# A change to a kernel

A Trainium2 kernel in raw Bass. Each change is traced through the code before it is run; then its result is given, and at the end why.

## The inputs

From the reference program:

~~~python
kernel_name = 'mk_gnn_preln_d4_gnn_r8_c2b613'
~~~

The reference program's inputs, by name, type and shape:

~~~text
x: float32 [1250, 512]
src: int32 [20000]
dst: int32 [20000]
edge_type_2: int32 [20000]
edge_weight: float32 [20000]
node_vec: float32 [1250]
L0_gnn_basis1: float32 [30, 512, 512]
L0_gnn_att1: float32 [2, 30]
L0_gnn_gate_w1: float32 [2, 512, 1]
L0_gnn_root1: float32 [512, 512]
L0_gnn_bias1: float32 [512]
L0_gnn_basis2: float32 [30, 512, 512]
L0_gnn_att2: float32 [2, 30]
L0_gnn_gate_w2: float32 [2, 512, 1]
L0_gnn_root2: float32 [512, 512]
L0_gnn_bias2: float32 [512]
L1_gnn_W0_1: float32 [512, 512]
L1_gnn_W1_1: float32 [512, 512]
L1_gnn_b1: float32 [512]
L1_gnn_W0_2: float32 [512, 512]
L1_gnn_W1_2: float32 [512, 512]
L1_gnn_b2: float32 [512]
L2_gnn_Ws_self: float32 [3, 512, 512]
L2_gnn_Ws_neigh: float32 [3, 512, 512]
L2_gnn_bs: float32 [3, 512]
L3_gnn_W: float32 [4, 512, 128]
L3_gnn_a: float32 [4, 256]
~~~

## The kernel

This version passes the check below. Parts that the changes do not touch are left out, as marked.

~~~python
from contextlib import ExitStack
import numpy as np
import concourse.bass as bass
from concourse import mybir
F32 = mybir.dt.float32
BF16 = mybir.dt.bfloat16
I32 = mybir.dt.int32
ALU = mybir.AluOpType
ACT = mybir.ActivationFunctionType
AX = mybir.AxisListType
NODES, H, EDGES, HEADS, LAT = 1250, 512, 20000, 4, 128
P = 125
NT = NODES // P
KT = H // 128
EC = EDGES // P
BUCKETS = NT * NT
CAP = 256
SLOTS = BUCKETS * CAP
CHUNKS = SLOTS // 128
BASES = 30
LN_EPS = 1e-5
NEG = -3.0e38
SLOPE = 0.2
RGCN0, RGCN1, CONV0, CONV1, SAGE0, SAGE1, SAGE2, GAT = range(8)
LAYERS = [RGCN0, RGCN1, CONV0, CONV1, SAGE0, SAGE1, SAGE2]
def is_rgcn(l):
    return l in (RGCN0, RGCN1)
def is_conv(l):
    return l in (CONV0, CONV1)
def is_sage(l):
    return l in (SAGE0, SAGE1, SAGE2)
def act_groups(l):
    return 3 if is_rgcn(l) else 1
def vec_groups(l):
    return 0 if l == GAT else 1
def build(nc, a, out):
    ctx = ExitStack()
    with ctx:
        def sb(name, shape, dt=F32):
            return ctx.enter_context(nc.sbuf_tensor(name, shape, dt))
        def sem(name):
            return ctx.enter_context(nc.semaphore(name))
        def scratch(name, shape, dt):
            return nc.dram_tensor(name, shape, dt, kind="Internal").ap()
        table_d = scratch("edge_table", [SLOTS, 4], F32)
        weight_d = scratch("adj_weight", [NT, P, NODES], F32)
        count_d = scratch("adj_count", [P, NT, NODES], BF16)
        typed_d = scratch("adj_typed", [P, 2, NT, NODES], BF16)
        count_rest_d = scratch("count_rest", [P, NT, NODES], BF16)
        typed_rest_d = scratch("typed_rest", [P, 2, NT, NODES], BF16)
        total_d = scratch("count_total", [P, NT, NODES], F32)
        x_d = scratch("x_resid", [3, NODES, H], F32)
        hin_d = scratch("conv_in", [NODES, H], F32)
        rows_d = scratch("gat_rows", [2, 8, NODES], F32)
        big = sb("big", [128, 12500 + NT * H])
        adj = big[:, 0:12500].bitcast(BF16).rearrange("p (r k n) -> p r k n", r=2, k=NT)
        selfs = big[:, 12500:].rearrange("p (t f) -> p t f", t=NT)
        running = big[0:P, 0:BUCKETS * EC].rearrange("p (b c) -> p b c", b=BUCKETS)
        zr = sb("zr", [128, 15360])
        parts = zr[:, :].bitcast(BF16).rearrange("p (r s k f) -> p r s k f", r=2, s=3, k=NT)
        zfull = zr[:, 0:NT * H].rearrange("p (k f) -> p k f", k=NT)
        hot = zr[0:P, 0:8000].bitcast(BF16).rearrange("p (b c) -> p b c", b=BUCKETS)
        basis_ring = zr[:, 8000:8000 + 4096].rearrange("p (n k f) -> p n k f", n=4, k=2)
        rk = zr[:, 12096:15360]
        h_all = sb("h_all", [128, NT, H])
        stage_w = h_all[:, 0:5, :].rearrange("p a b -> p (a b)")[:, 0:2500].rearrange("p (n k c) -> p n k c", n=2, k=NT)
        stage_c = h_all[:, 5:8, :].rearrange("p a b -> p (a b)")[:, 0:1250].bitcast(BF16).rearrange("p (n k c) -> p n k c", n=2, k=NT)
        wts = sb("wts", [128, 3, KT, H])
        hT = sb("hT", [128, 2, KT, P])
        bias = sb("bias", [128, 2, H])
        work = sb("work", [128, 8, H])
        zt = work[:, 0:2]
        xin = work[:, 2:4]
        hin = work[:, 4:6]
        ht_tmp = work[:, 6:8]
        onehots = work[:, :, :].rearrange("p a b -> p (a b)").bitcast(BF16)[:, 0:2 * 6 * 128].rearrange("p (n v c) -> p n v c", n=2, v=6)
        edges = sb("edges", [128, 2240])
        rec = edges[0:P, 0:640].rearrange("p (c f) -> p c f", f=4)
        slot = edges[0:P, 640:800].bitcast(I32)
        table = edges[:, 800:1600].rearrange("p (j f) -> p j f", f=4)
        iota4 = edges[:, 0:256].bitcast(BF16).rearrange("p (c j) -> p c j", j=4)
# ... lines 82 to 92 left out
        rest_row = work[:, :, :].rearrange("p a b -> p (a b)")[0:P, 1024:1024 + NODES].bitcast(BF16).rearrange("p (v c) -> p v c", v=2)
        ident = sb("ident", [128, 128])
        hT_flat = hT[:, :, :, :].rearrange("p a k c -> p (a k c)")
        diag = hT_flat[:, 0:512].rearrange("p (n c) -> p n c", n=4)
        tri = hT_flat[:, 512:640]
        ones_f = hT_flat[:, 640:768]
        rest_slab = hT_flat[0:P, 0:625].bitcast(BF16).rearrange("p (k c) -> p k c", k=NT)
        iota_c = sb("iota_c", [128, 128], BF16)
        ones_bf = sb("ones_bf", [128, EC], BF16)
        att = sb("att", [128, 2, 2 * BASES])
        gate_w = sb("gate_w", [128, 2, KT, 2])
        gates = sb("gates", [128, 2, 2])
        score_w = sb("score_w", [128, KT, 8])
        node_scale = sb("node_scale", [128, NT])
        inv_deg = sb("inv_deg", [128, NT])
        stats = sb("stats", [128, 6])
        mv = sb("mv", [128, 4])
        eps = sb("eps", [128, 1])
        fullest = sb("fullest", [128, 1])
        overflow = sb("overflow", [128, 1], I32)
        ps = ctx.enter_context(nc.psum_tensor("ps", [128, 8, 512], F32))
        const_ready = sem("const_ready")
        edge_in = sem("edge_in")
        dve_step = sem("dve_step")
        pool_step = sem("pool_step")
        totals_ready = sem("totals_ready")
        prefix_ready = sem("prefix_ready")
        slots_ready = sem("slots_ready")
        table_clear = sem("table_clear")
        scattered = sem("scattered")
        overflow_ready = sem("overflow_ready")
        raw_ready = sem("raw_ready")
        raw_step = sem("raw_step")
        chunk_hot = sem("chunk_hot")
        chunk_used = sem("chunk_used")
        row_stored = sem("row_stored")
        rest_in = sem("rest_in")
        rest_used = sem("rest_used")
        rest_out = sem("rest_out")
        rest_degree = sem("rest_degree")
        total_in = sem("total_in")
        table_in = sem("table_in")
        att_in = sem("att_in")
        basis_in = [sem(f"basis_in{n}") for n in range(4)]
# ... lines 137 to 198 left out
        work_flat = work[:, :, :].rearrange("p a b -> p (a b)")
        h_flat = h_all[:, :, :].rearrange("p a b -> p (a b)")
        wts_flat = wts[:, :, :, :].rearrange("p r k f -> p (r k f)")
        def pair_hot(m):
            def view(flat, floats):
                return flat[:, floats].bitcast(BF16).rearrange("p (v c j) -> p v c j", c=128, j=4)
            if m % 3 < 2:
                hots = view(work_flat, slice(1536 * (m % 3), 1536 * (m % 3 + 1)))
                return [hots[:, v] for v in range(6)], hots[:, 0:2], hots[:, 2:6]
            nodes = view(h_flat, slice(8 * H, 9 * H))
            coefs = view(work_flat, slice(3072, 4096))
            return [nodes[:, v] for v in range(2)] + [coefs[:, v] for v in range(4)], nodes, coefs
        def slab(n):
            return big[0:P, 5 * NODES + NODES * (n % 4):5 * NODES + NODES * (n % 4 + 1)]
        bucket = rk[0:P, 1600:1760]
        totals = rk[0:P, 1760:1860]
        before = rk[0:P, 1860:1960]
        rank = rk[0:P, 1960:2120]
        high = rk[0:P, 2120:2280]
        first_stats = rk[0:P, 2280:2280 + 6 * NT].rearrange("p (t v) -> p t v", v=6)
        first_mv = rk[0:P, 2340:2340 + 4 * NT].rearrange("p (t v) -> p t v", v=4)
        hh = zr[:, 0:NT * HEADS * (LAT + 1)].rearrange("p (t h f) -> p t h f", t=NT, h=HEADS)
        z0 = NT * HEADS * (LAT + 1)
        ad_rows = zr[:, z0:z0 + 4 * NODES].rearrange("p (h c) -> p h c", h=HEADS)
        neg_t = zr[:, z0 + 4 * NODES:z0 + 6 * NODES].rearrange("p (n c) -> p n c", n=2)
        attn_t = zr[:, z0 + 6 * NODES:z0 + 8 * NODES].rearrange("p (n c) -> p n c", n=2)
        hT_gat = zr[:, 10360:10360 + H * NT * P // 128].rearrange("p (t k c) -> p t k c", t=NT, k=KT)
        type1_in = zr[0:P, 7680:7680 + 5 * NODES].bitcast(BF16).rearrange("p (k n) -> p k n", k=NT)
        pos_t = h_flat[:, 0:3 * NODES].rearrange("p (n c) -> p n c", n=3)
        total_row = h_flat[0:P, 3 * NODES:4 * NODES]
        head_rows = wts_flat[:, 0:4 * NODES].rearrange("p (n v c) -> p n v c", n=2, v=2)
        top_rows = wts_flat[0:2 * NT, 4 * NODES:4 * NODES + 2 * P].rearrange("p (n c) -> p n c", n=2)
        score_rows = wts[0:8, 1].rearrange("p k f -> p (k f)")[:, 0:NODES]
        neg_vec = work_flat[0:P, 8 * H - NODES:8 * H]
        max_t = edges[0:P, 0:NODES].rearrange("p (k c) -> p k c", k=NT)
        a_both = work[:, 0:2, :]
# ... lines 235 to 240 left out
        def hT_tile(g):
            return hT[:, g % 2] if g < NT * GAT else hT_gat[:, g - NT * GAT]
        TOP_ROWS_AT = 3
        def vector_neg(i):
            return i >= (HEADS - 2) * NT and i % 2 == 1
        def top_bank(h):
            return 3 if h in (1, 2) else 7
        block = ctx.enter_context(nc.Block())
        def overflowed(eng):
            eng.wait_ge(overflow_ready, 1)
            return eng.value_load(overflow[0:1, 0:1], min_val=0, max_val=1)
        def rest_tiles_before(l):
            return NT * sum(not is_conv(m) for m in range(l))
        def rest_before(l):
            n = NT * sum(2 if is_rgcn(m) else 1 if is_sage(m) else 0 for m in range(l))
            return n + (NT if l > SAGE0 else 0)
        def rows(ap2d, t):
            return ap2d[t * P:(t + 1) * P, :]
        def z_before(l, kind):
            return NT * sum(kind(m) for m in range(l))
        def agg_before(l):
            return NT * l
        def splits_before(l):
            return NT * sum(2 if is_rgcn(m) else 1 if is_sage(m) else 0 for m in range(l))
        def loads_before(l):
            return sum(4 if is_rgcn(m) or m == GAT else 3 for m in range(l))
        def wait_tiles(eng, n):
            if n <= NT * GAT:
                eng.wait_ge(zvec_mm, n)
            else:
                eng.wait_ge(zact_mm, z_before(GAT, act_groups) + n - NT * GAT)
        FIRST_BASIS2 = 38
        BEFORE_Z = 16
        EARLY = BEFORE_Z + 3 * (NT - 1)
        TABLE_AT = EARLY - 5
        FIRST_STD = 46
        NBAS = 2 * BASES
        @block.sync
        def _(sp):
            sp.dma_start(rk[0:P, 0:160].bitcast(I32), a["src"].rearrange("(p c) -> p c", p=P)).then_inc(edge_in, 16)
            sp.dma_start(rk[0:P, 160:320].bitcast(I32), a["dst"].rearrange("(p c) -> p c", p=P)).then_inc(edge_in, 16)
            sp.dma_start(rk[0:P, 320:480].bitcast(I32), a["edge_type_2"].rearrange("(p c) -> p c", p=P)).then_inc(edge_in, 16)
            sp.dma_start(rk[0:P, 480:640], a["edge_weight"].rearrange("(p c) -> p c", p=P)).then_inc(edge_in, 16)
            def load_basis2(n):
                b, kh = divmod(n, 2)
                buffers = 4 if n < EARLY else 2
                if n >= buffers:
                    sp.wait_ge(basis2_used, n - buffers + 1)
                sp.dma_start(early_ring[:, n % 4] if n < EARLY else basis2_ring[:, n % 2],
                             a["L0_gnn_basis2"][b].rearrange("(k p) f -> p k f", p=128)[:, 2 * kh:2 * kh + 2, :]
                             ).then_inc(basis2_in[n % 4], 16)
            for n in range(NBAS):
                kh, b = divmod(n, BASES)
                if n == 8:
                    sp.dma_start(h_all[0:P], a["x"].rearrange("(t p) f -> p t f", p=P)).then_inc(first_x_in, 16)
                if n >= 4:
                    sp.wait_ge(basis_used, n - 3)
                sp.dma_start(basis_ring[:, n % 4],
                             a["L0_gnn_basis1"][b].rearrange("(k p) f -> p k f", p=128)[:, 2 * kh:2 * kh + 2, :]
                             ).then_inc(basis_in[n % 4], 16)
                if n == FIRST_BASIS2:
                    sp.wait_ge(slots_ready, 1)
                if FIRST_BASIS2 <= n < FIRST_BASIS2 + BEFORE_Z:
                    load_basis2(n - FIRST_BASIS2)
            general = overflowed(sp)
            for n in range(BEFORE_Z, EARLY):
                if n == TABLE_AT:
                    sp.wait_ge(scattered, 16 * EC)
                    with sp.If(general == 0):
                        sp.dma_start(table, table_d.rearrange("(p j) f -> p j f", p=128)).then_inc(table_in, 16)
                load_basis2(n)
            with sp.If(general == 0):
                for qd in range(NT):
                    sp.wait_ge(pair_act, 5 * (qd + 1))
                    sp.dma_start(weight_d[qd], stage_w[0:P, qd % 2].rearrange("p k c -> p (k c)")).then_inc(stage_out[qd % 2], 16)
                    sp.dma_start(count_d[:, qd, :], stage_c[0:P, qd % 2].rearrange("p k c -> p (k c)")).then_inc(stage_out[qd % 2], 16)
                for n in range(2):
                    sp.wait_ge(stage_out[n], 16 * NT)
            with sp.Else():
                for n, name in enumerate(("src", "dst", "edge_type_2")):
                    sp.dma_start(raw_in[:, n * EC:(n + 1) * EC].bitcast(I32), a[name].rearrange("(p c) -> p c", p=P)).then_inc(raw_ready, 16)
                sp.dma_start(raw_in[:, 3 * EC:], a["edge_weight"].rearrange("(p c) -> p c", p=P)).then_inc(raw_ready, 16)
                with sp.Fori(0, NT) as qd:
                    sp.wait_ge(pair_typed, 5 * qd + 6)
                    sp.dma_start(weight_d[bass.ds(qd, 1)].rearrange("o p n -> p (o n)"), stage_w[0:P, 0].rearrange("p k c -> p (k c)")).then_inc(row_stored, 16)
                    sp.dma_start(total_d[:, bass.ds(qd, 1), :].rearrange("p o n -> p (o n)"), stage_w[0:P, 1].rearrange("p k c -> p (k c)")).then_inc(row_stored, 16)
                    sp.dma_start(count_d[:, bass.ds(qd, 1), :].rearrange("p o n -> p (o n)"), stage_c[0:P, 0].rearrange("p k c -> p (k c)")).then_inc(row_stored, 16)
                    sp.dma_start(count_rest_d[:, bass.ds(qd, 1), :].rearrange("p o n -> p (o n)"), stage_c[0:P, 1].rearrange("p k c -> p (k c)")).then_inc(row_stored, 16)
                    for r in range(2):
                        sp.dma_start(typed_rest_d[:, r, bass.ds(qd, 1), :].rearrange("p o n -> p (o n)"), rest_row[:, r, :]).then_inc(row_stored, 16)
                sp.wait_ge(row_stored, 96 * NT)
            def load_rests(l, src):
                wait_tiles(sp, NT * (l + 1))
                rels = 2 if is_rgcn(l) else 1
                for n in range(NT * rels if l != SAGE0 else 2 * NT):
                    t, r = divmod(n % NT if l == SAGE0 else n, rels)
                    if rest_before(l) + n:
                        sp.wait_ge(rest_used, rest_before(l) + n)
                    sp.dma_start(rest_slab, src(r, t)).then_inc(rest_in, 16)
            def typed_rest(r, t):
                return typed_rest_d[:, r, :, t * P:(t + 1) * P]
            def count_rest(r, t):
                return count_rest_d[:, t, :].rearrange("p (k c) -> p k c", k=NT)
# ... lines 344 to 372 left out
            def load_head_rows(h):
                sp.wait_ge(top_row, h + 1)
                sp.dma_start(rows_d[1].rearrange("(v h) (t c) -> h v t c", v=2, t=NT)[h], top_rows[:, h % 2, :]).then_inc(rows_stored, 16)
                sp.wait_ge(rows_stored, 16 * (h + 2))
                if h >= 2:
                    sp.wait_ge(expd, NT * (h - 1))
                for v in range(2):
                    sp.dma_start(head_rows[:, h % 2, v, :], rows_d[1, 4 * v + h].partition_broadcast(128)).then_inc(headrow_in[h % 2], 16)
# ... lines 381 to 396 left out
        def _(pool):
            pool.dma_start(att[:, 0, :], a["L0_gnn_att1"].rearrange("r b -> (r b)").partition_broadcast(128)).then_inc(att_in, 16)
            pool.dma_start(att[:, 1, :], a["L0_gnn_att2"].rearrange("r b -> (r b)").partition_broadcast(128)).then_inc(att_in, 16)
            pool.memset(ident[:, :], 0.0).then_inc(pool_step, 1)
            pool.memset(tri[:, :], 1.0).then_inc(pool_step, 1)
            pool.memset(ones_bf[:, :], 1.0).then_inc(const_ready, 1)
            pool.memset(ones_f, 1.0).then_inc(const_ready, 1)
            pool.memset(eps[:, :], LN_EPS).then_inc(const_ready, 1)
            pool.iota(iota_c[:, :], [[1, 128]], base=0, channel_multiplier=0,
                      allow_small_or_imprecise_dtypes=True).then_inc(const_ready, 1)
            pool.memset(table, -1.0).then_inc(pool_step, 1)
            pool.wait_ge(pool_step, 3)
            pool.affine_select(out=ident[:, :], in_=ident[:, :], compare_op=ALU.not_equal, fill=1.0,
                               base=0, pattern=[[-1, 128]], channel_multiplier=1).then_inc(const_ready, 1)
            pool.affine_select(out=tri[:, :], in_=tri[:, :], compare_op=ALU.is_gt, fill=0.0,
                               base=0, pattern=[[1, 128]], channel_multiplier=-1).then_inc(const_ready, 1)
            pool.dma_start(table_d.rearrange("(p j) f -> p j f", p=128), table).then_inc(table_clear, 16)
            def load_layer(l):
                if is_rgcn(l):
# ... lines 416 to 434 left out
            def load_x(q, src):
                if q >= 2:
                    pool.wait_ge(x_ready, q - 1)
                    pool.wait_ge(x_stored[q % 2], 16 * ((q - 2) // 2 + 1))
                pool.dma_start(xin[0:P, q % 2], src).then_inc(x_in[q % 2], 16)
# ... lines 440 to 442 left out
            pool.wait_ge(table_clear, 16)
            pool.wait_ge(slots_ready, 1)
            for c in range(EC):
                pool.indirect_dma_start(table_d, bass.IndirectOffsetOnAxis(slot[:, c:c + 1], 0), rec[:, c, :], None,
                                        bounds_check=SLOTS - 1, oob_is_err=False).then_inc(scattered, 16)
            for l in LAYERS:
                wait_tiles(pool, NT * (l + 1))
# ... lines 450 to 460 left out
                    def load(t):
                        load_x(NT * blk + t, rows(a["x"] if blk == 0 else x_d[blk - 1], t))
                        if l == CONV1:
                            pool.dma_start(hin[0:P, t % 2], rows(hin_d, t)).then_inc(hin_in[t % 2], 16)
# ... lines 465 to 470 left out
                        if l == RGCN1:
                            pool.wait_ge(h_ready, NT * (l + 1) + t + 1)
                            pool.dma_start(rows(hin_d, t), h_all[0:P, t]).then_inc(hin_stored, 16)
                        if t + 2 < NT:
                            load(t + 2)
                    if l == RGCN1:
                        pool.wait_ge(hin_stored, 16 * NT)
            pool.wait_ge(x_stored[0], 16 * 15)
            pool.wait_ge(x_stored[1], 16 * 15)
            pool.dma_start(selfs[0:P], x_d[2].rearrange("(t p) f -> p t f", p=P)).then_inc(x3_in, 16)
            pool.wait_ge(agg_mm, agg_before(GAT))
            pool.memset(hh[:, :, :, LAT:LAT + 1], 1.0).then_inc(gat_in, 1)
        @block.tensor
        def _(pe):
            pe.wait_ge(const_ready, 6)
            def prefix_product():
                pe.wait_ge(totals_ready, 1)
                pe.matmul(ps[0:P, 4, 0:BUCKETS], lhsT=tri[0:P, 0:P], rhs=totals, start=True, stop=True)
                pe.matmul(ps[:, 4, 128:128 + BUCKETS], lhsT=ones_f[0:P, :], rhs=totals, start=True, stop=True).then_inc(prefix_ready, 1)
            for n in range(NBAS):
                kh, b = divmod(n, BASES)
                if n == BASES:
                    pe.wait_ge(combined_out, 1)
                pe.wait_ge(basis_in[n % 4], 16 * (n // 4 + 1))
                pe.wait_ge(diag_ready, n + 1)
                for r in range(2):
                    for k in range(2):
                        last = pe.matmul(ps[:, 2 * r + k, :], lhsT=diag[:, 2 * (n % 2) + r, :], rhs=basis_ring[:, n % 4, k, :],
                                         start=(b == 0), stop=(b == BASES - 1))
                last.then_inc(basis_used, 1)
                if n == 14:
                    prefix_product()
            def transpose_tile(l, t):
                g = NT * l + t
                pe.wait_ge(h_ready, g + 1)
                if g >= 2:
                    pe.wait_ge(hT_ready, g - 1)
                for k in range(KT):
                    last = pe.transpose(ps[:, g % 2, k * P:(k + 1) * P], h_all[0:P, t, k * 128:(k + 1) * 128], ident[0:P, 0:P])
                last.then_inc(transposed, 1)
            def product(bank, l, t, w):
                g = NT * l + t
                for k in range(KT):
                    last = pe.matmul(bank, lhsT=hT_tile(g)[:, k, :], rhs=w(k), start=(k == 0), stop=(k == KT - 1))
                return last
            def act_bank(q):
                if q >= 2:
                    pe.wait_ge(zact_out, q - 1)
                return ps[0:P, 2 + q % 2, :]
            def vec_bank(q):
                if q >= 2:
                    pe.wait_ge(zvec_out, q - 1)
                return ps[0:P, 4 + q % 2, :]
# ... lines 524 to 617 left out
            with pe.If(general == 0):
                for m in range(BUCKETS // 2):
# ... lines 620 to 630 left out
                    last.then_inc(hot_used, 1)
                pe.wait_ge(pair_act, BUCKETS // 2)
            with pe.Else():
                with pe.Fori(0, NT) as qd:
                    with pe.Fori(0, NT // 2) as qp:
                        pe.wait_ge(pair_typed, 5 * qd + qp + 1)
                        for bb in range(2):
                            def chunk(c, first, last_one):
                                pe.wait_ge(chunk_hot, (10 * qd + 2 * qp + bb) * EC + c + 2)
                                for v, (left, right) in enumerate((((1, 0), (0,)), ((0, 5), (0,)), ((0, 0), (1,)), ((0, 0), (2, 3, 4)))):
                                    for rr in right:
                                        last = pe.matmul(ps[:, bb, v * P:(v + 1) * P], lhsT=onehots[0:P, left[0], left[1], :],
                                                         rhs=onehots[0:P, 0, rr, 0:P], start=first and v == 0,
                                                         stop=last_one, skip_group_check=True)
                                last.then_inc(chunk_used, 1)
# ... lines 646 to 648 left out
                            chunk(EC - 1, False, True)
                pe.wait_ge(pair_typed, BUCKETS // 2 + 1)
            aggregate(RGCN0)
            for l in LAYERS[1:]:
# ... lines 653 to 670 left out
            def transpose_tops(h):
                pe.wait_ge(top_ready, h + 1)
                pe.transpose(ps[0:2 * NT, top_bank(h), 256:256 + P], score2[0:P, h].rearrange("p v t -> p (v t)"),
                             ident[0:P, 0:P]).then_inc(top_transposed, 1)
            pe.wait_ge(zact_out, z_before(GAT + 1, act_groups))
            transpose_tops(0)
            transpose_tops(1)
            pe.wait_ge(gat_in, 1)
            for h in range(HEADS):
                pe.wait_ge(top_row, max(2, h + 1))
                for k in range(NT):
                    if k == TOP_ROWS_AT and 1 <= h < HEADS - 1:
# ... lines 683 to 693 left out
        def _(act):
            act.wait_ge(const_ready, 6)
            act.wait_ge(att_in, 32)
            def copy_half(kh):
                act.wait_ge(basis_used, BASES * (kh + 1))
                for r in range(2):
                    last = act.activation(wts[:, r, 2 * kh:2 * kh + 2, :], ps[:, 2 * r:2 * r + 2, :], ACT.Copy)
                last.then_inc(combined_out, 1)
            def std(q):
                act.wait_ge(var_ready, q + 1)
                act.activation(mv[0:P, 2:3], mv[0:P, 1:2], ACT.Sqrt, bias=eps[0:P, :]).then_inc(std_ready, 1)
            for n in range(NBAS):
# ... lines 706 to 710 left out
                if n == FIRST_STD:
                    act.wait_ge(first_var, 1)
                    act.activation(first_mv[:, :, 2], first_mv[:, :, 1], ACT.Sqrt, bias=eps[0:P, :]).then_inc(first_std, 1)
                for r in range(2):
                    last = act.activation(diag[:, 2 * (n % 2) + r, :], ident[:, :], ACT.Copy,
# ... lines 716 to 718 left out
            def copy_hT(l, t):
                g = NT * l + t
                act.wait_ge(transposed, g + 1)
                if g >= 2 and l != GAT:
                    wait_tiles(act, g - 1)
                act.activation(hT_tile(g).rearrange("p k c -> p (k c)"), ps[:, g % 2, 0:KT * P], ACT.Copy).then_inc(hT_ready, 1)
# ... lines 725 to 753 left out
            wait_tiles(act, NT)
            act.wait_ge(basis2_used, EARLY)
            act.activation(wts[:, 0:2].rearrange("p r k f -> p (r k f)"), early_sum.rearrange("p r k f -> p (r k f)"), ACT.Copy).then_inc(sum_moved, 1)
            def empty_pair(m):
# ... lines 758 to 760 left out
                def blk(v):
                    return ps[0:P, bank:bank + 2, v * P:(v + 1) * P]
                def typed(r):
                    return adj[0:P, r, qd, 2 * qp * P:2 * (qp + 1) * P].rearrange("p (n c) -> p n c", n=2)
                act.activation(typed(0), blk(0), ACT.Copy)
                act.activation(typed(1), blk(1), ACT.Copy, scale=-1.0).then_inc(pair_typed, 1)
                if qp == 0 and qd >= 2:
                    act.wait_ge(stage_out[qd % 2], 32 * (qd // 2))
                act.activation(stage_c[0:P, qd % 2, 2 * qp:2 * qp + 2, :], blk(2), ACT.Copy)
                act.activation(stage_w[0:P, qd % 2, 2 * qp:2 * qp + 2, :], blk(3), ACT.Copy).then_inc(pair_act, 1)
            general = overflowed(act)
            with act.If(general == 0):
# ... lines 773 to 787 left out
            def copy_top_rows(h):
                act.wait_ge(top_transposed, h + 1)
                if h >= 2:
                    act.wait_ge(rows_stored, 16 * h)
                act.activation(top_rows[:, h % 2, :], ps[0:2 * NT, top_bank(h), 256:256 + P], ACT.Copy).then_inc(top_row, 1)
            def below_pos(i):
                h, k = divmod(i, NT)
                if k == 0:
                    act.wait_ge(headrow_in[h % 2], 32 * (h // 2 + 1))
                if i >= 3:
                    act.wait_ge(attn, i - 2)
                if not vector_neg(i):
                    act.activation(neg_t[0:P, i % 2], head_rows[0:P, h % 2, 1, :], ACT.Relu, bias=minus_slope_dst[0:P, k, h:h + 1])
                act.activation(pos_t[0:P, i % 3], head_rows[0:P, h % 2, 0, :], ACT.Relu, bias=minus_dst[0:P, k, h:h + 1]).then_inc(pos_ready, 1)
# ... lines 802 to 813 left out
        def _(dve):
            steps = [0]
            def step(ins):
                steps[0] += 1
                ins.then_inc(dve_step, 1)
                dve.wait_ge(dve_step, steps[0])
            dve.wait_ge(const_ready, 6)
            dve.wait_ge(edge_in, 64)
            sd, quo, low = rk[0:P, 640:960], rk[0:P, 960:1280], rk[0:P, 1280:1600]
            dve.tensor_copy(sd, rk[0:P, 0:320].bitcast(I32))
            step(dve.tensor_scalar(rec[:, :, 2], rk[0:P, 320:480].bitcast(I32), 0, None, ALU.not_equal))
            step(dve.tensor_scalar(quo, sd, float(P), None, ALU.is_ge))
            for k in range(2, NT):
                step(dve.scalar_tensor_tensor(quo, sd, float(k * P), quo, ALU.is_ge, ALU.add))
            step(dve.scalar_tensor_tensor(low, quo, -float(P), sd, ALU.mult, ALU.add))
            dve.tensor_copy(rec[:, :, 0], low[:, 0:EC])
            dve.tensor_copy(rec[:, :, 1], low[:, EC:2 * EC])
            dve.tensor_copy(rec[:, :, 3], rk[0:P, 480:640])
            step(dve.scalar_tensor_tensor(bucket, quo[:, EC:2 * EC], float(NT), quo[:, 0:EC], ALU.mult, ALU.add))
            for b in range(BUCKETS):
                last = dve.tensor_scalar(hot[:, b, :], bucket, float(b), 0.0, ALU.is_equal, ALU.add, accum_out=totals[:, b:b + 1])
            last.then_inc(totals_ready, 1)
            dve.wait_ge(prefix_ready, 1)
            dve.tensor_copy(before, ps[0:P, 4, 0:BUCKETS])
            step(dve.tensor_reduce(fullest[:, :], ps[:, 4, 128:128 + BUCKETS], AX.X, ALU.max))
            dve.tensor_scalar(overflow[:, :], fullest[:, :], CAP + 0.5, None, ALU.is_ge).then_inc(overflow_ready, 1)
            for b in range(BUCKETS):
                last = dve.tensor_tensor_scan(running[:, b, :], ones_bf[0:P, :], hot[:, b, :], before[:, b:b + 1], ALU.mult, ALU.add)
            step(last)
            step(dve.tensor_tensor(running, running, hot, ALU.mult))
            step(dve.tensor_reduce(rank, running.rearrange("p b c -> p c b"), AX.X, ALU.add))
            step(dve.tensor_scalar(high, rank, 128.5, -float(128 * CHUNKS - 1), ALU.is_ge, ALU.mult))
            step(dve.scalar_tensor_tensor(high, bucket, 2.0, high, ALU.mult, ALU.add))
            step(dve.tensor_scalar(rank, rank, -1.0, float(CHUNKS), ALU.add, ALU.mult))
            step(dve.tensor_tensor(rank, rank, high, ALU.add))
            dve.tensor_copy(slot, rank).then_inc(slots_ready, 1)
            def norm_relu(q, xt, ht):
                step(dve.bn_stats(stats[0:P, :], xt))
                dve.bn_aggr(mv[0:P, 0:2], stats[0:P, :]).then_inc(var_ready, 1)
                dve.wait_ge(std_ready, q + 1)
                step(dve.reciprocal(mv[0:P, 3:4], mv[0:P, 2:3]))
                step(dve.tensor_scalar(ht, xt, mv[0:P, 0:1], mv[0:P, 3:4], ALU.subtract, ALU.mult))
                dve.tensor_scalar(ht, ht, 0.0, None, ALU.max).then_inc(h_ready, 1)
            def sum_basis2(n, sums):
                b, kh = divmod(n, 2)
                dve.wait_ge(basis2_in[n % 4], 16 * (n // 4 + 1))
                if n >= 2:
                    dve.wait_ge(basis2_used, n - 1)
                half = early_ring[:, n % 4] if n < EARLY else basis2_ring[:, n % 2]
                for r in range(2):
                    w = sums[:, r, 2 * kh:2 * kh + 2, :]
# ... lines 865 to 885 left out
            for t in range(NT):
                dve.tensor_scalar(h_all[0:P, t], h_all[0:P, t], 0.0, None, ALU.max).then_inc(h_ready, 1)
            summed = [BEFORE_Z]
            for n in range(6, BEFORE_Z):
                sum_basis2(n, early_sum)
            def one_more(l):
                if l == RGCN0 and summed[0] < EARLY:
                    sum_basis2(summed[0], early_sum)
                    summed[0] += 1
            dve.wait_ge(node_in, 16)
            def self_terms_and_splits(l):
                s = splits_before(l)
                dve.wait_ge(weights_in, 16 * loads_before(l + 1))
                for t in range(NT):
# ... lines 900 to 910 left out
                    if is_conv(l):
                        dve.scalar_tensor_tensor(selfs[0:P, t], bank, node_scale[0:P, t:t + 1], bias[0:P, l % 2, :],
                                                 ALU.mult, ALU.add).then_inc(zvec_out, 1)
                    else:
                        dve.tensor_tensor(selfs[0:P, t], bank, bias[0:P, l % 2, :], ALU.add).then_inc(zvec_out, 1)
                    one_more(l)
            def epilogue(l, t):
# ... lines 918 to 927 left out
                if l in (RGCN0, CONV0, SAGE0, SAGE1):
                    dve.tensor_scalar(h_all[0:P, t], tmp, 0.0, None, ALU.max).then_inc(h_ready, 1)
                    return
                q = NT * (RGCN1, CONV1, SAGE2).index(l) + t
# ... lines 932 to 941 left out
            def add_rests(l):
# ... lines 943 to 946 left out
                with dve.If(general != 0):
                    for t in range(NT):
                        dve.wait_ge(rest_used, first + (t + 1) * rels)
                        if is_sage(l):
                            dve.scalar_tensor_tensor(selfs[0:P, t], ps[0:P, 6, :], inv_deg[0:P, t:t + 1], selfs[0:P, t], ALU.mult, ALU.add).then_inc(rest_out, 1)
                        else:
                            dve.tensor_tensor(selfs[0:P, t], ps[0:P, 6, :], selfs[0:P, t], ALU.add).then_inc(rest_out, 1)
                    dve.wait_ge(rest_out, rest_tiles_before(l) + NT)
            self_terms_and_splits(RGCN0)
            def all_edges():
                dve.wait_ge(raw_ready, 64)
                started = [0]
                def first(ins):
                    started[0] += 1
                    ins.then_inc(raw_step, 1)
                    dve.wait_ge(raw_step, started[0])
# ... lines 963 to 978 left out
                with dve.Fori(0, NT) as qd:
                    with dve.Fori(0, NT // 2) as qp:
                        done = [0]
                        def mark(ins):
                            done[0] += 1
                            ins.then_inc(raw_step, 1)
                        def wait_marks():
                            dve.wait_ge(raw_step, started[0] + (5 * qd + qp) * per_pair + done[0])
                        for bb in range(2):
                            dve.wait_ge(chunk_hot, (10 * qd + 2 * qp + bb) * EC + 1)
                            mark(dve.tensor_scalar(rel_node[:, 0, :], raw_node[:, 0, :], tile_base[:, bass.ds(2 * qp + bb, 1)], None, ALU.subtract))
                            mark(dve.tensor_scalar(rel_node[:, 1, :], raw_node[:, 1, :], tile_base[:, bass.ds(qd, 1)], None, ALU.subtract))
                            with dve.Fori(0, EC) as c:
                                wait_marks()
                                dve.wait_ge(chunk_used, (10 * qd + 2 * qp + bb) * EC + c + 1)
                                src, dst = rel_node[:, 0, bass.ds(c, 1)], rel_node[:, 1, bass.ds(c, 1)]
                                dve.tensor_scalar(onehots[0:P, 0, 0, :], iota_c[0:P, :], src, None, ALU.is_equal)
# ... lines 996 to 998 left out
                                dve.tensor_scalar(onehots[0:P, 0, 5, :], iota_c[0:P, :], dst, raw_type[:, 1, bass.ds(c, 1)], ALU.is_equal, ALU.mult)
                                dve.tensor_scalar(onehots[0:P, 1, 0, :], iota_c[0:P, :], dst, raw_type[:, 0, bass.ds(c, 1)], ALU.is_equal, ALU.mult).then_inc(chunk_hot, 1)
                        dve.wait_ge(chunk_used, (10 * qd + 2 * qp + 2) * EC + 1)
                        def blk(v):
                            return ps[0:P, 0:2, v * P:(v + 1) * P]
                        def cols(ap):
                            return ap[:, bass.ds(qp * (2 * P), 2 * P)].rearrange("p (n c) -> p n c", n=2)
# ... lines 1006 to 1019 left out
                        dve.tensor_copy(cols(stage_w[0:P, 0].rearrange("p k c -> p (k c)")), blk(3)).then_inc(pair_typed, 1)
                    dve.wait_ge(row_stored, 96 * qd + 96)
            general = overflowed(dve)
            steps_before = steps[0]
            with dve.If(general == 0):
                dve.wait_ge(table_in, 16)
                dve.tensor_copy(iota4, iota_c[:, :].unsqueeze(2).broadcast_to([128, 128, 4]))
                dve.tensor_copy(node_bf, table[:, :, 0:2].rearrange("p j v -> p v j"))
# ... lines 1028 to 1033 left out
                for m in range(BUCKETS // 2 + 1):
                    if m < BUCKETS // 2:
                        if m >= 3:
                            dve.wait_ge(hot_used, m - 2)
                        dve.tensor_tensor(pair_hot(m)[1], iota4.unsqueeze(1).broadcast_to([128, 2, 128, 4]),
                                          node_bf[:, :, 4 * m:4 * m + 4].unsqueeze(2).broadcast_to([128, 2, 128, 4]), ALU.is_equal).then_inc(nodes_hot, 1)
                    if m >= 1:
                        of, _, coefs = pair_hot(m - 1)
                        dve.wait_ge(nodes_hot, m)
                        dve.tensor_tensor(coefs, of[1].unsqueeze(1).broadcast_to([128, 4, 128, 4]),
                                          coef_bf[:, :, 4 * m - 4:4 * m].unsqueeze(2).broadcast_to([128, 4, 128, 4]), ALU.mult).then_inc(hot_ready, 1)
                for n in range(2):
                    dve.wait_ge(stage_out[n], 16 * NT)
# ... lines 1047 to 1058 left out
            def score_weights(n):
                v, kp = divmod(n, 2)
                if n == 0:
                    dve.wait_ge(weights_in, 16 * loads_before(GAT + 1))
                    dve.wait_ge(a_in, 32)
                prod = hin[:, :, :]
                step(dve.tensor_tensor(prod, wts[:, 0, 2 * kp:2 * kp + 2, :], a_both[:, v:v + 1, :].broadcast_to([128, 2, H]), ALU.mult))
                step(dve.tensor_reduce(score_w[:, 2 * kp:2 * kp + 2, 4 * v:4 * v + 4], prod.rearrange("p k (h f) -> p k h f", h=HEADS), AX.X, ALU.add))
                dve.engine_nop().then_inc(score_w_ready, 1)
            for l in LAYERS[1:]:
# ... lines 1069 to 1071 left out
                if l == SAGE0:
                    dve.wait_ge(deg_mm, 1)
                    step(dve.tensor_copy(inv_deg[0:P, :], ps[0:P, 6, 0:NT]))
                    with dve.If(general != 0):
                        dve.wait_ge(rest_used, rest_before(l) + NT)
                        dve.tensor_tensor(inv_deg[0:P, :], inv_deg[0:P, :], ps[0:P, 7, 0:NT], ALU.add).then_inc(rest_degree, 1)
                        dve.wait_ge(rest_degree, 1)
                    step(dve.tensor_scalar(inv_deg[0:P, :], inv_deg[0:P, :], 1.0, None, ALU.max))
# ... lines 1080 to 1086 left out
                if l == SAGE1:
                    dve.wait_ge(typed_in, 32)
                    dve.tensor_tensor(adj[0:P, 1], adj[0:P, 1], type1_in, ALU.add).then_inc(gat_typed, 1)
            step(dve.tensor_scalar(adj[0:P, 0], adj[0:P, 0], 0.0, NEG, ALU.is_equal, ALU.mult))
            dve.wait_ge(score_mm, NT)
# ... lines 1092 to 1094 left out
            def tile_top(h, t):
                step(dve.tensor_tensor_reduce(max_t, adj[0:P, 0, :, t * P:(t + 1) * P], ad_rows[0:P, h, :].rearrange("p (k c) -> p k c", k=NT),
                                              1.0, NEG, ALU.add, ALU.max, top[0:P, h, t:t + 1]))
            def finish_tops(h):
                src = score[0:P, :, 4 + h]
                step(dve.tensor_tensor(top[0:P, h], top[0:P, h], src, ALU.add))
                step(dve.scalar_tensor_tensor(top[0:P, h], top[0:P, h], SLOPE, top[0:P, h], ALU.mult, ALU.max))
                dve.tensor_tensor(score2[0:P, h, 0], top[0:P, h], src, ALU.subtract)
                dve.scalar_tensor_tensor(score2[0:P, h, 1], src, -SLOPE, top[0:P, h], ALU.mult, ALU.add).then_inc(top_ready, 1)
            dve.wait_ge(adrow_in, 16 * HEADS)
            for h in range(2):
# ... lines 1106 to 1108 left out
            def finish_head(h):
                dve.wait_ge(attn_used, NT * (h + 1))
                b0 = 4 * (h % 2)
                den = ps[0:P, b0:b0 + 3, 0:3 * (LAT + 1)].rearrange("p n (c f) -> p n c f", c=3)[:, :, :, LAT]
                step(dve.tensor_scalar(rden[0:P, 0:9].rearrange("p (n c) -> p n c", n=3), den, 1e-30, None, ALU.max))
                step(dve.tensor_scalar(rden[0:P, 9:10], ps[0:P, b0 + 3, LAT:LAT + 1], 1e-30, None, ALU.max))
                step(dve.reciprocal(rden[0:P], rden[0:P]))
                for t in range(NT):
                    c0 = (t % 3) * (LAT + 1)
                    x = selfs[0:P, t, h * LAT:(h + 1) * LAT]
                    last = dve.scalar_tensor_tensor(x, ps[0:P, b0 + t // 3, c0:c0 + LAT], rden[0:P, t:t + 1], x, ALU.mult, ALU.add)
                last.then_inc(head_out, 1)
            dve.wait_ge(gat_typed, 1)
            dve.wait_ge(x3_in, 16)
            def smaller(i):
                h, k = divmod(i, NT)
                if vector_neg(i):
                    dve.tensor_scalar(neg_vec, head_rows[0:P, h % 2, 1, :], minus_slope_dst[0:P, k, h:h + 1], 0.0,
                                      ALU.add, ALU.max).then_inc(neg_ready, 1)
                    dve.wait_ge(neg_ready, sum(vector_neg(j) for j in range(i + 1)))
                dve.wait_ge(pos_ready, i + 1)
                neg = neg_vec if vector_neg(i) else neg_t[0:P, i % 2]
                dve.tensor_tensor(pos_t[0:P, i % 3], pos_t[0:P, i % 3], neg, ALU.min).then_inc(below, 1)
            def attention(count, ready):
                smaller(0)
                for i in range(HEADS * NT):
# ... lines 1135 to 1139 left out
                    ready(i)
                    dve.tensor_tensor(attn_t[0:P, i % 2], pos_t[0:P, i % 3], count(i), ALU.mult).then_inc(attn, 1)
                    if i % NT == 1 and i > NT:
                        finish_head(i // NT - 1)
# ... lines 1144 to 1154 left out
_INS = ["x", "src", "dst", "edge_type_2", "edge_weight", "node_vec",
# ... lines 1156 to 1159 left out
def kernel(**inputs):
# ... lines 1161 to 1164 left out
    for name in _INS:
        arr = np.ascontiguousarray(inputs[name])
        arrays[f"in_{name}"] = arr
        args[name] = nc.dram_tensor(f"in_{name}", arr.shape, mybir.dt.from_np(arr.dtype), kind="ExternalInput").ap()
    out = nc.dram_tensor("out_x", (NODES, H), F32, kind="ExternalOutput").ap()
# ... lines 1170 to 1173 left out
~~~

## The check

Each version is built for the chip and then run in the instruction-level simulator with its race detector on. The run must end, and the outputs must be finite and agree with the reference within bounds. A version can fail by a data race, a semaphore race, a deadlock, NaN or inf, wrong values, a read of memory that it has not written, or a refusal by the build. The simulator fills memory that was never written with NaN and refuses most reads of bytes that still belong to an earlier tile.

## Change 1, to the kernel above

~~~diff
--- before.py
+++ after.py
@@ -55,11 +55,13 @@
         big = sb("big", [128, 12500 + NT * H])
         adj = big[:, 0:12500].bitcast(BF16).rearrange("p (r k n) -> p r k n", r=2, k=NT)
         selfs = big[:, 12500:].rearrange("p (t f) -> p t f", t=NT)
-        running = big[0:P, 0:BUCKETS * EC].rearrange("p (b c) -> p b c", b=BUCKETS)
         zr = sb("zr", [128, 15360])
         parts = zr[:, :].bitcast(BF16).rearrange("p (r s k f) -> p r s k f", r=2, s=3, k=NT)
         zfull = zr[:, 0:NT * H].rearrange("p (k f) -> p k f", k=NT)
-        hot = zr[0:P, 0:8000].bitcast(BF16).rearrange("p (b c) -> p b c", b=BUCKETS)
+        tile_hot = zr[0:P, 0:NT * EC].rearrange("p (k c) -> p k c", k=NT)
+        same_dst = zr[0:P, 1600:1600 + NT * EC].rearrange("p (k c) -> p k c", k=NT)
+        running = zr[0:P, 3200:3200 + NT * EC].rearrange("p (k c) -> p k c", k=NT)
+        chosen = zr[0:P, 4800:4800 + NT * EC].rearrange("p (k c) -> p k c", k=NT)
         basis_ring = zr[:, 8000:8000 + 4096].rearrange("p (n k f) -> p n k f", n=4, k=2)
         rk = zr[:, 12096:15360]
         h_all = sb("h_all", [128, NT, H])
@@ -108,15 +110,18 @@
         stats = sb("stats", [128, 6])
         mv = sb("mv", [128, 4])
         eps = sb("eps", [128, 1])
-        fullest = sb("fullest", [128, 1])
         overflow = sb("overflow", [128, 1], I32)
         ps = ctx.enter_context(nc.psum_tensor("ps", [128, 8, 512], F32))
         const_ready = sem("const_ready")
         edge_in = sem("edge_in")
         dve_step = sem("dve_step")
         pool_step = sem("pool_step")
-        totals_ready = sem("totals_ready")
-        prefix_ready = sem("prefix_ready")
+        firsts_ready = sem("firsts_ready")
+        firsts_spread = sem("firsts_spread")
+        tails_ready = sem("tails_ready")
+        carry_ready = sem("carry_ready")
+        faults_ready = sem("faults_ready")
+        faults_summed = sem("faults_summed")
         slots_ready = sem("slots_ready")
         table_clear = sem("table_clear")
         scattered = sem("scattered")
@@ -211,12 +216,18 @@
         def slab(n):
             return big[0:P, 5 * NODES + NODES * (n % 4):5 * NODES + NODES * (n % 4 + 1)]
         bucket = rk[0:P, 1600:1760]
-        totals = rk[0:P, 1760:1860]
-        before = rk[0:P, 1860:1960]
-        rank = rk[0:P, 1960:2120]
-        high = rk[0:P, 2120:2280]
-        first_stats = rk[0:P, 2280:2280 + 6 * NT].rearrange("p (t v) -> p t v", v=6)
-        first_mv = rk[0:P, 2340:2340 + 4 * NT].rearrange("p (t v) -> p t v", v=4)
+        first_diag = rk[0:P, 1760:1760 + P]
+        same_tile = rk[0:P, 1888:1888 + P]
+        later_tile = zr[0:P, 6400:6400 + P]
+        drops = zr[0:P, 6528:6528 + EC]
+        tails = zr[0:P, 6688:6688 + NT]
+        starts = zr[0:P, 6698:6698 + NT]
+        faults = zr[0:P, 6708:6708 + 4]
+        skipped = zr[:, 6712:6713]
+        rank = rk[0:P, 2016:2176]
+        high = rk[0:P, 2176:2336]
+        first_stats = rk[0:P, 2336:2336 + 6 * NT].rearrange("p (t v) -> p t v", v=6)
+        first_mv = rk[0:P, 2396:2396 + 4 * NT].rearrange("p (t v) -> p t v", v=4)
         hh = zr[:, 0:NT * HEADS * (LAT + 1)].rearrange("p (t h f) -> p t h f", t=NT, h=HEADS)
         z0 = NT * HEADS * (LAT + 1)
         ad_rows = zr[:, z0:z0 + 4 * NODES].rearrange("p (h c) -> p h c", h=HEADS)
@@ -269,12 +280,11 @@
                 eng.wait_ge(zvec_mm, n)
             else:
                 eng.wait_ge(zact_mm, z_before(GAT, act_groups) + n - NT * GAT)
-        FIRST_BASIS2 = 38
-        BEFORE_Z = 16
-        EARLY = BEFORE_Z + 3 * (NT - 1)
-        TABLE_AT = EARLY - 5
-        FIRST_STD = 46
+        FIRST_BASIS2 = 12
+        BEFORE_Z = 46
         NBAS = 2 * BASES
+        EARLY = NBAS
+        FIRST_STD = 18
         @block.sync
         def _(sp):
             sp.dma_start(rk[0:P, 0:160].bitcast(I32), a["src"].rearrange("(p c) -> p c", p=P)).then_inc(edge_in, 16)
@@ -298,18 +308,14 @@
                 sp.dma_start(basis_ring[:, n % 4],
                              a["L0_gnn_basis1"][b].rearrange("(k p) f -> p k f", p=128)[:, 2 * kh:2 * kh + 2, :]
                              ).then_inc(basis_in[n % 4], 16)
-                if n == FIRST_BASIS2:
-                    sp.wait_ge(slots_ready, 1)
                 if FIRST_BASIS2 <= n < FIRST_BASIS2 + BEFORE_Z:
                     load_basis2(n - FIRST_BASIS2)
             general = overflowed(sp)
             for n in range(BEFORE_Z, EARLY):
-                if n == TABLE_AT:
-                    sp.wait_ge(scattered, 16 * EC)
-                    with sp.If(general == 0):
-                        sp.dma_start(table, table_d.rearrange("(p j) f -> p j f", p=128)).then_inc(table_in, 16)
                 load_basis2(n)
+            sp.wait_ge(scattered, 16 * EC)
             with sp.If(general == 0):
+                sp.dma_start(table, table_d.rearrange("(p j) f -> p j f", p=128)).then_inc(table_in, 16)
                 for qd in range(NT):
                     sp.wait_ge(pair_act, 5 * (qd + 1))
                     sp.dma_start(weight_d[qd], stage_w[0:P, qd % 2].rearrange("p k c -> p (k c)")).then_inc(stage_out[qd % 2], 16)
@@ -483,10 +489,15 @@
         @block.tensor
         def _(pe):
             pe.wait_ge(const_ready, 6)
-            def prefix_product():
-                pe.wait_ge(totals_ready, 1)
-                pe.matmul(ps[0:P, 4, 0:BUCKETS], lhsT=tri[0:P, 0:P], rhs=totals, start=True, stop=True)
-                pe.matmul(ps[:, 4, 128:128 + BUCKETS], lhsT=ones_f[0:P, :], rhs=totals, start=True, stop=True).then_inc(prefix_ready, 1)
+            def spread_firsts():
+                pe.wait_ge(firsts_ready, 1)
+                pe.matmul(ps[0:P, 4, 0:P], lhsT=ones_f[0:P, 0:P], rhs=first_diag, start=True, stop=True).then_inc(firsts_spread, 1)
+            def carry_ranks():
+                pe.wait_ge(tails_ready, 1)
+                pe.matmul(ps[0:P, 5, 0:NT], lhsT=same_tile, rhs=tails, start=True, stop=True).then_inc(carry_ready, 1)
+            def sum_faults():
+                pe.wait_ge(faults_ready, 1)
+                pe.matmul(ps[:, 4, 256:260], lhsT=ones_f[0:P, :], rhs=faults, start=True, stop=True).then_inc(faults_summed, 1)
             for n in range(NBAS):
                 kh, b = divmod(n, BASES)
                 if n == BASES:
@@ -498,8 +509,12 @@
                         last = pe.matmul(ps[:, 2 * r + k, :], lhsT=diag[:, 2 * (n % 2) + r, :], rhs=basis_ring[:, n % 4, k, :],
                                          start=(b == 0), stop=(b == BASES - 1))
                 last.then_inc(basis_used, 1)
-                if n == 14:
-                    prefix_product()
+                if n == 1:
+                    spread_firsts()
+                if n == 4:
+                    carry_ranks()
+                if n == 7:
+                    sum_faults()
             def transpose_tile(l, t):
                 g = NT * l + t
                 pe.wait_ge(h_ready, g + 1)
@@ -829,24 +844,42 @@
             dve.tensor_copy(rec[:, :, 0], low[:, 0:EC])
             dve.tensor_copy(rec[:, :, 1], low[:, EC:2 * EC])
             dve.tensor_copy(rec[:, :, 3], rk[0:P, 480:640])
-            step(dve.scalar_tensor_tensor(bucket, quo[:, EC:2 * EC], float(NT), quo[:, 0:EC], ALU.mult, ALU.add))
-            for b in range(BUCKETS):
-                last = dve.tensor_scalar(hot[:, b, :], bucket, float(b), 0.0, ALU.is_equal, ALU.add, accum_out=totals[:, b:b + 1])
-            last.then_inc(totals_ready, 1)
-            dve.wait_ge(prefix_ready, 1)
-            dve.tensor_copy(before, ps[0:P, 4, 0:BUCKETS])
-            step(dve.tensor_reduce(fullest[:, :], ps[:, 4, 128:128 + BUCKETS], AX.X, ALU.max))
-            dve.tensor_scalar(overflow[:, :], fullest[:, :], CAP + 0.5, None, ALU.is_ge).then_inc(overflow_ready, 1)
-            for b in range(BUCKETS):
-                last = dve.tensor_tensor_scan(running[:, b, :], ones_bf[0:P, :], hot[:, b, :], before[:, b:b + 1], ALU.mult, ALU.add)
-            step(last)
-            step(dve.tensor_tensor(running, running, hot, ALU.mult))
-            step(dve.tensor_reduce(rank, running.rearrange("p b c -> p c b"), AX.X, ALU.add))
+            qs, qd = quo[:, 0:EC], quo[:, EC:2 * EC]
+            dve.tensor_scalar(first_diag, ident[0:P, 0:P], qd[:, 0:1], None, ALU.mult).then_inc(firsts_ready, 1)
+            dve.scalar_tensor_tensor(bucket, qd, float(NT), qs, ALU.mult, ALU.add)
+            dve.memset(same_dst[:, :, 0:1], 0.0)
+            dve.tensor_tensor(same_dst[:, :, 1:EC], qd[:, 1:EC].unsqueeze(1).broadcast_to([P, NT, EC - 1]),
+                              qd[:, 0:EC - 1].unsqueeze(1).broadcast_to([P, NT, EC - 1]), ALU.is_equal)
+            step(dve.tensor_tensor(tile_hot, qs.unsqueeze(1).broadcast_to([P, NT, EC]),
+                                   iota_c[0:P, 0:NT].unsqueeze(2).broadcast_to([P, NT, EC]), ALU.is_equal))
+            hot_row, same_row, running_row = (v.rearrange("p k c -> p (k c)") for v in (tile_hot, same_dst, running))
+            step(dve.tensor_tensor_scan(running_row, same_row, hot_row, 0.0, ALU.mult, ALU.add))
+            dve.tensor_copy(tails, running[:, :, EC - 1])
+            dve.tensor_copy(starts, tile_hot[:, :, 0])
+            dve.wait_ge(firsts_spread, 1)
+            dve.scalar_tensor_tensor(same_tile, ps[0:P, 4, 0:P], qd[:, EC - 1:EC], tri[0:P, 0:P], ALU.is_equal, ALU.mult).then_inc(tails_ready, 1)
+            step(dve.scalar_tensor_tensor(later_tile, ps[0:P, 4, 0:P], qd[:, EC - 1:EC], tri[0:P, 0:P], ALU.is_lt, ALU.mult))
+            dve.tensor_reduce(faults[:, 0:1], later_tile, AX.X, ALU.max)
+            step(dve.tensor_tensor(drops[:, 0:EC - 1], qd[:, 1:EC], qd[:, 0:EC - 1], ALU.is_lt))
+            dve.tensor_reduce(faults[:, 1:2], drops[:, 0:EC - 1], AX.X, ALU.max)
+            dve.memset(faults[:, 3:4], 0.0)
+            dve.wait_ge(carry_ready, 1)
+            step(dve.tensor_tensor(tile_hot[:, :, 0], ps[0:P, 5, 0:NT], starts, ALU.add))
+            step(dve.tensor_tensor_scan(running_row, same_row, hot_row, 0.0, ALU.mult, ALU.add))
+            step(dve.tensor_copy(tile_hot[:, :, 0], starts))
+            step(dve.tensor_tensor(chosen, running, tile_hot, ALU.mult))
+            step(dve.tensor_reduce(rank, chosen.rearrange("p k c -> p c k"), AX.X, ALU.add))
+            step(dve.tensor_scalar(high, rank, CAP + 0.5, None, ALU.is_ge))
+            dve.tensor_reduce(faults[:, 2:3], high, AX.X, ALU.max).then_inc(faults_ready, 1)
             step(dve.tensor_scalar(high, rank, 128.5, -float(128 * CHUNKS - 1), ALU.is_ge, ALU.mult))
             step(dve.scalar_tensor_tensor(high, bucket, 2.0, high, ALU.mult, ALU.add))
             step(dve.tensor_scalar(rank, rank, -1.0, float(CHUNKS), ALU.add, ALU.mult))
-            step(dve.tensor_tensor(rank, rank, high, ALU.add))
-            dve.tensor_copy(slot, rank).then_inc(slots_ready, 1)
+            dve.tensor_tensor(rank, rank, high, ALU.add)
+            dve.wait_ge(faults_summed, 1)
+            step(dve.tensor_reduce(skipped, ps[:, 4, 256:260], AX.X, ALU.add))
+            dve.tensor_scalar(overflow[:, :], skipped, 0.5, None, ALU.is_ge).then_inc(overflow_ready, 1)
+            step(dve.tensor_scalar(skipped, skipped, float(SLOTS), None, ALU.mult))
+            dve.tensor_scalar(slot, rank, skipped[0:P], None, ALU.add).then_inc(slots_ready, 1)
             def norm_relu(q, xt, ht):
                 step(dve.bn_stats(stats[0:P, :], xt))
                 dve.bn_aggr(mv[0:P, 0:2], stats[0:P, :]).then_inc(var_ready, 1)
~~~

### Trace

1. Hunks, in order.
 - `running` and `hot` leave `big[0:16000]` and `zr[0:8000]`. `tile_hot`, `same_dst`, `running`, `chosen` take `zr` columns 0, 1600, 3200, 4800, each 1600 floats.
 - `fullest`, `totals_ready` and `prefix_ready` go. Six semaphores arrive: firsts_ready/firsts_spread, tails_ready/carry_ready, faults_ready/faults_summed.
 - `rk` is re-cut from column 1760. `later_tile`, `drops`, `tails`, `starts`, `faults`, `skipped` sit at `zr[6400:6713]`.
 - FIRST_BASIS2 goes 38→12, BEFORE_Z 16→46, EARLY 43→60, FIRST_STD 46→18.
 - Sync loses the `slots_ready` wait; the `scattered` wait and the table load move after the early loads.
 - PE gets three small products, after n = 1, 4, 7, in banks 4, 5, 4.
 - Vector ranks edges by runs of equal dst tile, and flags faults into `overflow`.

2. Layout. `chosen` ends at 6400; `later_tile` is 6400–6524, `drops` 6528–6687, `tails` 6688–6697, `starts` 6698–6707, `faults` 6708–6711, `skipped` 6712. `basis_ring` starts at 8000. In `rk`, `bucket` ends at 1760, `first_diag` at 1885, `same_tile` spans 1888–2012, `rank` 2016–2175, `high` 2176–2335, `first_stats` 2336–2395, `first_mv` 2396–2435; `rk` holds 3264. No two overlap.

3. What did the removed `slots_ready` wait protect? It stood before the first `early_ring` DMA. The definitions of `early_ring` and `early_sum` are left out. `parts` covers all of `zr` and is filled during the RGCN0 products, while early loads still go on, so a ring in `zr` would not have survived before either. `running` in `big` was the natural reason for the wait, and it no longer lies there. The printed lines show no remaining conflict.

4. Is the ranking right? Edges lie as `(p c)`, so partition p holds 160 consecutive edges. `same_dst[:, :, 0:1]` is 0, so one 1600-long scan `state = same*state + hot` restarts for each src tile k and each dst run. `tails` is the count in the final run of a partition.
 `first_diag` is diag(first dst tile); ones times it puts first[m] in every row of bank 4. `tri[k,m]` is 1 where m−k>0. So `same_tile[k,m] = (first[m]==last[k])*(m>k)`, and the product gives partition m the sum of `tails[k]` over earlier partitions ending in its first tile. With nondecreasing dst tiles that is the carry. It is added at column 0, the scan repeated, column 0 restored from `starts`, and `chosen` sums to a 1-based rank. The integers are small and exact in fp32.

5. What if dst tiles are not sorted? `drops` flags a decrease inside a partition, `later_tile` flags first[m]<last[k] for m>k, and column 2 flags rank≥256.5. Column 3 is cleared. The sum of 125 rows, at most 375, gives `overflow`=1, and `slot` gets at least one SLOTS added: at most about 9.6M plus a rank term near 4M, below 2^24. `bounds_check=SLOTS - 1, oob_is_err=False` drops those rows, and the general branch rebuilds from raw edges. Both kinds of input are answered.

6. Synchronisation of the three products. `firsts_ready` is on the `first_diag` write; `ident` and `tri` are covered by `const_ready` 6. `tails` and `starts` precede `same_tile`, which carries `tails_ready`; Vector is strict FIFO, and the old `totals` used a last-instruction increment the same way. The Trainium skill warns that a Vector read after a Vector write needs a semaphore. Scan, reduce and product inputs all come after a `step`. The unstepped `rank` add is followed by the stepped `skipped` reduce before `slot` reads it. The two remaining unsynchronised pairs are writes after reads (`high` after the faults reduce, `skipped` after `overflow`). The writer there follows the reader in a FIFO whose next operation waits for the pipe to empty unless it starts early; even an early write trails the element reads at the same addresses.

7. PSUM. The skill makes two engines in one bank and quadrant a collision. Bank 4: the first product ends before Vector reads it (`firsts_spread`); the second waits for `faults_ready`, after both reads; Vector then waits `faults_summed`. Bank 5 is read behind `carry_ready`. Basis accumulation uses banks 0–3, so its groups keep their bits. In bank 4 the `start=True` writes cover all cells read: 0:125 on P rows, 256:260 on 128 rows.

8. Operands. `scalar_tensor_tensor` has one PSUM tensor and one SBUF tensor, starting at partition 0, with a [P,1] scalar. `tensor_tensor(tile_hot[:, :, 0], ps..., starts)` likewise has a single PSUM input. Broadcast views are three-dimensional. The scan's initial `0.0` is an immediate where a pointer stood; the Trainium skill does not speak against it.

9. Deadlock in the front part? PE stops at n=1, 4, 7 for Vector, which needs only edges, GpSimd's constants (`const_ready`) and those products. Sync first blocks on basis2 at n=16 (`basis2_used`≥1). Scalar stops at n=18 for `first_var`. The six hidden sums 0–5 need Sync to reach n=17, which needs `basis_used`≥14; diags through 17 are out, so that count arrives whichever side of `first_var` the sums lie. Then sums 6–45 run without PE. At n=57 Sync loads basis2 45 after `basis2_used`≥42, which Vector supplies.

10. The tail: 14 sums remain (46–59), done by `one_more`. The passing version made 27 in that place, because Scalar waited for `basis2_used` 43 there; 14 fit. Sync issues those loads after `overflowed(sp)`, with four ring slots: n=59 waits for 56, supplied by those sums. `scattered` needs only `slots_ready` and `table_clear`; `table_in` still precedes Vector's wait.

11. With EARLY = NBAS, count 60 no longer implies `sum_moved`. Could PE read `wts` before Scalar's copy? The RGCN1 products need `hT_ready` from Scalar's later `copy_hT`, and Scalar is FIFO, so the copy is done. Overwriting `early_sum` by `adj` on the fast path is Scalar's own later work, behind its wait on `sum_moved`. In the general path the adj-writing lines and Vector's wait are left out.

12. Weighing. No failure follows from the printed lines. The riskiest access is the early `early_ring` DMA without `slots_ready`; moving `running` out of `big` is what closes it, with the ring's address unseen. A pass is forecast, with a race over hidden buffers as the remaining risk.

Verdict before the run: it passes the check (chance of passing: 77 in 100).

### Result

The version failed with a data race.

~~~text
RaceCondition: Single-core race (core 0)
WRITE(zr) without proper synchronization with prior op READ(zr) which is DVE instruction #36, but this WRITE is only synchronized with DVE instructions through #35.
Prior Instruction I-11766 : DVE TensorReduce wait:S[dve_step]>=21 out=[dt.float32@zr_set+6710:[[15360, 125], [1, 1]]] in=[dt.float32@zr_set+14272:[[15360, 125], [1, 160]]] op=AluOpType.max axis=AxisListType.X  update:S[faults_ready]++1
Current Instruction I-11767 : DVE TensorScalarPtr out=[dt.float32@zr_set+14272:[[15360, 125], [1, 160]]] in=[dt.float32@zr_set+14112:[[15360, 125], [1, 160]], 128.5, -25599] op0=AluOpType.is_ge reverse0=False op1=AluOpType.mult reverse1=False apply_transpose=False is_tensor_scalar_addr=False is_scalar_tensor_tensor=False is_tensor_tensor_scan=False negate_second_output=False  update:S[dve_step]++1
~~~

## Trying a fix

Step 6 found this pair but wrongly cleared it: `zr` 14272 is `high`, read by I-11766 (#36, which raises `faults_ready`) and overwritten by I-11767, synchronised only through #35. FIFO order is no completion. Its other pair, `skipped` after `overflow`, was cleared by the same reasoning; the fix gives both writers waits.

~~~diff
--- before.py
+++ after.py
@@ -872,4 +872,5 @@
             step(dve.tensor_scalar(high, rank, CAP + 0.5, None, ALU.is_ge))
             dve.tensor_reduce(faults[:, 2:3], high, AX.X, ALU.max).then_inc(faults_ready, 1)
+            dve.wait_ge(faults_ready, 1)
             step(dve.tensor_scalar(high, rank, 128.5, -float(128 * CHUNKS - 1), ALU.is_ge, ALU.mult))
             step(dve.scalar_tensor_tensor(high, bucket, 2.0, high, ALU.mult, ALU.add))
@@ -879,4 +880,5 @@
             step(dve.tensor_reduce(skipped, ps[:, 4, 256:260], AX.X, ALU.add))
             dve.tensor_scalar(overflow[:, :], skipped, 0.5, None, ALU.is_ge).then_inc(overflow_ready, 1)
+            dve.wait_ge(overflow_ready, 1)
             step(dve.tensor_scalar(skipped, skipped, float(SLOTS), None, ALU.mult))
             dve.tensor_scalar(slot, rank, skipped[0:P], None, ALU.add).then_inc(slots_ready, 1)
~~~

Each wait names the count raised by the very reader whose operand is about to be overwritten, so both writes follow completed reads. Both increments come from Vector instructions already issued, so neither wait can deadlock, and the other waiters still need only count 1. The other printed Vector rewrites follow a later `step`. The remaining risk is a second fault behind the first: the earlier `early_ring` loads or the longer early sums, whose buffers are left out. A pass is favoured. Chance of passing: 77 in 100.

The patched version passed the check.

The pass confirms that the wait on `faults_ready` closes the reported race; it was not run on a chip. Vector gives up starting each overwrite before its reader ends. The pass does not show that the `overflow_ready` wait is needed. "The other printed Vector rewrites follow a later `step`" is too wide: the rewrites of `pair_hot(m)[1]` from m = 3 on wait on `hot_used`.

## Why change 1 failed

The deciding rule comes from the message: a Vector write after a Vector read of the same bytes needs synchronisation, and program order does not count. Before the change the same `high` write had no earlier reader of `high` among the ranking lines, so none was needed. Harm on a chip is unclear: the Trainium skill's Vector engine page says a next operation that is not held starts before the pipe empties, but measures only stale reads after writes.

The trace in hindsight. Step 6 went wrong where it closed the pair with "even an early write trails the element reads at the same addresses". The helper `step` increments and then waits after its own instruction, so the `step` around the overwrite gave no wait in front of it.

The address argument is also unsound. The overwrite is a single-source fp32 `tensor_scalar`, SBUF to SBUF, with an even count of 160. By the Vector engine page named above that qualifies for 2×_2P, where the second port starts writing half-way, at element 80, rather than trailing an ascending reader.

The second pair of step 6, `skipped` written after the `overflow` read, has a wait in the patched version. The message names only the first pair, so it does not show whether the check would have objected to the second.

Step 12 then named `early_ring` the riskiest access and left both pairs out of the weighing. Its sentence "No failure follows from the printed lines" was false, since both instructions of the race are printed.

Step 9's "Then sums 6–45 run without PE" is also false, though it did not cause the failure: each of these sums waits for a load that Sync issues only after a wait on `basis_used`, which PE raises.

To carry over. When a Vector sequence reuses a scratch buffer, look between the last reader and the next writer for a wait that covers the reader's completion, and remember that a `step` around the writer waits only after it. Do not close a write-after-read pair between two Vector compute instructions by queue order or by element order at equal addresses.
